# A change to a kernel

A Trainium2 kernel in raw Bass. Each change is traced through the code before it is run; then its result is given, and at the end why.

## The inputs

From the reference program:

~~~python
kernel_name = 'mk_cond_resid_d2_seqx_r2_b44e0b'
_drawn_inputs = setup_inputs
def setup_inputs(seed: int=0):
    np.random.seed(seed)
    _w = jnp.asarray
    def _rec_inputs():
        import jax
        import jax.numpy as jnp
        _rk = jax.random.key(seed)
        x = -0.000125 + 0.9999 * jax.random.normal(jax.random.fold_in(_rk, 1), (8, 512, 2048), jnp.float32)
        _lenS = 512 - jax.random.randint(jax.random.fold_in(_rk, 7), (8,), 0, max(1, 512 // 4) + 1, jnp.int32)
        _lenS2 = 512 - jax.random.randint(jax.random.fold_in(_rk, 8), (8,), 0, max(1, 512 // 4) + 1, jnp.int32)
        itok_B_3_7 = jax.random.randint(jax.random.fold_in(_rk, 11), (8,), 3, 8, jnp.int32)
        itok_B_0_15 = jax.random.randint(jax.random.fold_in(_rk, 12), (8,), 0, 16, jnp.int32)
        return (x, itok_B_3_7, itok_B_0_15)
    x, itok_B_3_7, itok_B_0_15 = _rec_inputs()
    def _L0_cond_setup():
        import jax, jax.numpy as jnp
        import numpy as np
        RANK = 16
        ALPHA = 16.0
        SCALING = ALPHA / RANK
        N_ADAPTERS = 8
        IN_F = 2048
        OUT_F = 2048
        BATCH = 4
        SEQ = 1024
        key = jax.random.key(seed)
        kx, ka, kb, ki = jax.random.split(key, 4)
        x = jax.random.normal(kx, (BATCH, SEQ, IN_F), dtype=jnp.float32)
        A = jax.random.normal(ka, (N_ADAPTERS, OUT_F, RANK), dtype=jnp.float32) * 0.02
        B = jax.random.normal(kb, (N_ADAPTERS, RANK, IN_F), dtype=jnp.float32) * 0.02
        adapter_ids = jax.random.randint(ki, (BATCH,), 0, N_ADAPTERS, dtype=jnp.int32)
        return {'x': x, 'A': A, 'B': B, 'adapter_ids': adapter_ids}
    _L0_cond_all = _L0_cond_setup()
    _L0_cond_in = {k: v for k, v in _L0_cond_all.items() if k in ('A', 'B')}
    del _L0_cond_all
    def _L1_cond_setup():
        import jax, jax.numpy as jnp
        import numpy as np
        SCALING = 16.0 / 16
        key = jax.random.key(seed)
        k1, k2, k3, k4, k5 = jax.random.split(key, 5)
        B, S, D_IN, D_OUT, R, N_ADPT = (8, 1024, 2048, 2048, 16, 16)
        x = jax.random.normal(k1, (B, S, D_IN), dtype=jnp.float32)
        adapter_indices = jax.random.randint(k2, (B,), 0, N_ADPT, dtype=jnp.int32)
        W = jax.random.normal(k3, (D_IN, D_OUT), dtype=jnp.float32) * 0.02
        lora_A = jax.random.normal(k4, (N_ADPT, D_IN, R), dtype=jnp.float32) * 0.02
        lora_B = jax.random.normal(k5, (N_ADPT, R, D_OUT), dtype=jnp.float32) * 0.02
        return {'x': x, 'adapter_indices': adapter_indices, 'W': W, 'lora_A': lora_A, 'lora_B': lora_B}
    _L1_cond_all = _L1_cond_setup()
    _L1_cond_in = {k: v for k, v in _L1_cond_all.items() if k in ('W', 'lora_A', 'lora_B')}
    del _L1_cond_all
    return {'x': x, 'itok_B_3_7': itok_B_3_7, 'itok_B_0_15': itok_B_0_15, 'L0_cond_A': _L0_cond_in['A'], 'L0_cond_B': _L0_cond_in['B'], 'L1_cond_W': _L1_cond_in['W'], 'L1_cond_lora_A': _L1_cond_in['lora_A'], 'L1_cond_lora_B': _L1_cond_in['lora_B']}
def setup_inputs(seed=0):
    import zlib
    import numpy as np
    out = dict(_drawn_inputs(seed))
    spreads = {}
    factors = {}
    for name, (base, spread) in spreads.items():
        noise = np.random.default_rng([zlib.crc32(name.encode()), seed]).standard_normal(out[name].shape)
        drawn = base * np.exp(spread * noise) if base else spread * noise
        out[name] = jnp.asarray(drawn.astype(out[name].dtype))
    for name, factor in factors.items():
        out[name] = (out[name] * factor).astype(out[name].dtype)
    return out
~~~

## The kernel

This version passes the check below. Lines that stand in the diff are not repeated here, as marked.

~~~python
from contextlib import ExitStack
import concourse.bass as bass
from concourse import mybir
F32 = mybir.dt.float32
F32R = mybir.dt.float32r
# ... lines 6 to 12 stand in the diff
    C = D // P
    N = xT.shape[3]
    HALF = C // 2
# ... lines 16 to 22 stand in the diff
        def pb(name, shape):
            return ctx.enter_context(nc.psum_tensor(name, shape, F32))
        def sem(name):
            return ctx.enter_context(nc.semaphore(name))
        h_hi = [sb(f"h_hi{i}", [P, C, N], F32R) for i in range(2)]
        h_lo = [sb(f"h_lo{i}", [P, C, N], F32R) for i in range(2)]
        w_raw = [sb(f"w_raw{i}", [P, C + 1, P]) for i in range(2)]
        w_hi = [sb(f"w_hi{i}", [P, C + 1, P], F32R) for i in range(2)]
        w_lo = [sb(f"w_lo{i}", [P, C, P], F32R) for i in range(2)]
# ... lines 32 to 39 stand in the diff
        xr_stk = sb("xr_stk", [P, N], F32R)
        y_out = [sb(f"y_out{i}", [P, N]) for i in range(2)]
# ... lines 42 to 78 stand in the diff
        @block.sync
        def _(sp):
            sp.dma_start(ids[:, 0, :], ids0).then_inc(ids_loaded, 16)
            sp.dma_start(ids[:, 1, :], ids1).then_inc(ids_loaded, 16)
            sp.wait_ge(ids_loaded, 32)
            def id0(b):
                return sp.value_load(ids[0:1, 0, bass.ds(b, 1)], min_val=0, max_val=NA0 - 1)
            def id1(b):
                return sp.value_load(ids[0:1, 1, bass.ds(b, 1)], min_val=0, max_val=NA1 - 1)
            def rows_rep(dst, src):
                return dst, src.unsqueeze(0).broadcast_to([REP, R, src.shape[-1]])
            def load_w(b, j, u, a1, first=False):
                if not first:
                    sp.wait_ge(w_lo_done, b * C + j - 1)
                sp.dma_start(w_raw[u][:, 0:C, :], W[bass.ds(j, 1), :, :, :].rearrange("a p c n -> (a p) c n")
                             ).then_inc(w_loaded[u], 16)
                dst, src = rows_rep(w_raw[u][:, C, :], B1[bass.ds(a1, 1), :, bass.ds(j * P, P)]
                                    .rearrange("a r n -> (a r) n"))
                sp.dma_start(dst, src).then_inc(w_loaded[u], 16)
            def load_x(bp, j, u, first=False):
                if not first:
                    sp.wait_ge(lo_done, bp * C + j - 1)
                sp.dma_start(xh[u][:, :, :], xT[bass.ds(bp * HALF + j, 1), :, :, :]
                             .rearrange("a p c n -> (a p) c n")).then_inc(x_loaded[u], 16)
            def load_a(bp, k, u, a0, first=False):
                if not first:
                    sp.wait_ge(a_lo_done, bp * HALF + k - 1)
# ... lines 106 to 137 stand in the diff
            def batch(b, prep=True, first=False):
# ... lines 139 to 145 stand in the diff
                        load_w(b, j, u, a1_now)
                    if kind == "x":
                        load_x(b + 1, j, u)
                    elif kind == "h":
                        load_a(b + 1, j - HALF, u, a0)
                    if not (first and isinstance(j, int) and j < 3):
                        store_y(b * C + j - 3, 1 - u)
                ahead = 2 if first else 0
                for jj in range(ahead):
                    for u in range(2):
                        slot(jj, u, "x")
                if prep:
# ... lines 158 to 164 stand in the diff
                else:
                    with sp.Fori(0, HALF) as jj:
                        for u in range(2):
                            slot(jj, u, None)
            batch(0, first=True)
            with sp.Fori(1, NB - 1) as b:
                batch(b)
            batch(NB - 1, prep=False)
# ... lines 173 to 244 stand in the diff
            batch(NB - 1, 1, prep=False)
        @block.vector
        def _(dve):
            def split_w(s, u):
                dve.wait_ge(w_hi_done, s + 1)
                dve.tensor_tensor(w_hi[u][P // 2:P, C, :], w_raw[u][P // 2:P, C, :],
# ... lines 251 to 287 stand in the diff
                dve.wait_ge(h_hi_done, n + 1)
                dve.tensor_tensor(h_lo[par][:, two(2 * k), :], xh[u][:, :, :],
# ... lines 290 to 300 stand in the diff
                                  ALU.add).then_inc(y_hi_added, 1)
                dve.wait_ge(y_hi_added, s + 1)
# ... lines 303 to 337 stand in the diff
                            split_w(b * C + j + 1, 1 - u)
                            finish_y(b, par, j, u)
# ... lines 340 to 373 stand in the diff
                last.then_inc(hd_done, 1)
            def main(b, par, j, u, chunks):
                for c in chunks:
                    if c == 0:
                        pe.wait_ge(w_lo_done, b * C + j + 1)
                    for w, h in ((w_hi, h_hi), (w_hi, h_lo), (w_lo, h_hi)):
# ... lines 380 to 422 stand in the diff
    from concourse.bass_utils import run_bass_kernel_spmd
    nb, n, d = x.shape
    c = d // P
    a0, b0, w, a1, b1 = (np.asarray(v) for v in (L0_cond_A, L0_cond_B, L1_cond_W, L1_cond_lora_A,
                                                 L1_cond_lora_B))
    r = a0.shape[2]
    laid = {
        "xT": np.asarray(x).transpose(0, 2, 1).reshape(nb, c // 2, 2, P, n).transpose(0, 1, 3, 2, 4)
                           .reshape(nb * c // 2, P, 2, n),
# ... lines 432 to 437 stand in the diff
        "B1": b1,
    }
    nc = bacc.Bacc("TRN2", target_bir_lowering=False, num_devices=1)
    arrays, args = {}, []
    for name in _INS:
        a = np.ascontiguousarray(laid[name])
        arrays[f"in_{name}"] = a
        args.append(nc.dram_tensor(f"in_{name}", a.shape, mybir.dt.from_np(a.dtype), kind="ExternalInput").ap())
    out = nc.dram_tensor("out_y", (nb * c, P, n), F32, kind="ExternalOutput").ap()
    lora_residual_program(nc, *args, out)
    got = run_bass_kernel_spmd(nc, [arrays], core_ids=[0]).results[0]["out_y"]
    return np.ascontiguousarray(got.reshape(nb, d, n).transpose(0, 2, 1))
~~~

## The check

Each version is built for the chip and then run in the instruction-level simulator with its race detector on. The run must end, and the outputs must be finite and agree with the reference within bounds. A version can fail by a data race, a semaphore race, a deadlock, NaN or inf, wrong values, a read of memory that it has not written, or a refusal by the build. The simulator fills memory that was never written with NaN and refuses most reads of bytes that still belong to an earlier tile. The race detector takes semaphore waits and drains, with what follows from them, as order. Queue order serves between TensorE's matmuls and transposes, except in the row-tile case below; on another engine it does not order a compute instruction's write after an earlier compute instruction's read, whatever the distance. It also counts as data races, when nothing orders them, two engines on one PSUM bank and 32-partition quadrant, reads included; two matmuls from different row tiles of one tiling mode into one bank and quadrant; and two Pool instructions in which different Q7 cores both read or both write the same 16 partitions, the cores being counted from each operand's start partition. A wait on an engine's compute instruction covers its earlier compute instructions. Most reads of SBUF or PSUM bytes last written under another tensor's name are refused, padding included.

## Change 1, to the kernel above

~~~diff
--- before.py
+++ after.py
@@ -6,7 +6,7 @@
 I32 = mybir.dt.int32
 ALU = mybir.AluOpType
 P = 128
-def lora_residual_program(nc, xT, ids0, ids1, A0, B0, W, A1, B1, yT):
+def lora_residual_program(nc, xT, ids0, ids1, A0, A0n, B0, W, A1, B1, yT):
     NB = ids0.shape[1]
     NA0, R, D = A0.shape
     NA1 = B1.shape[0]
@@ -16,7 +16,7 @@
     REP = P // R
     BANDS = 4
     BAND = P // BANDS
-    LEAD = 5
+    LEAD = 9
     with ExitStack() as ctx:
         def sb(name, shape, dt=F32):
             return ctx.enter_context(nc.sbuf_tensor(name, shape, dt))
@@ -32,8 +32,10 @@
         xh = [sb(f"xh{i}", [P, 2, N]) for i in range(2)]
         b_raw = sb("b_raw", [P, C, R])
         a1_raw = sb("a1_raw", [P, C, R])
-        b_stk = [sb(f"b_stk{i}", [P, 2, BANDS, 2, R], F32R) for i in range(2)]
-        a1_stk = [sb(f"a1_stk{i}", [P, 2, BANDS, 2, R], F32R) for i in range(2)]
+        a0_raw = sb("a0_raw", [P, C, R])
+        lr_stk = [sb(f"lr_stk{i}", [P, 2, 2, 2, 2, R], F32R) for i in range(2)]
+        a0_rep = [sb(f"a0_rep{i}", [P, 2, REP, R]) for i in range(2)]
+        g_stk = sb("g_stk", [P, 2, 2, 2, R], F32R)
         a_raw = [sb(f"a_raw{i}", [P, 2 * P]) for i in range(2)]
         a_stk = [sb(f"a_stk{i}", [P, 2 * P], F32R) for i in range(2)]
         bx_stk = sb("bx_stk", [P, N], F32R)
@@ -42,37 +44,43 @@
         ids = sb("ids", [1, 2, NB], I32)
         y_ps = [pb(f"y_ps{i}", [P, N]) for i in range(2)]
         hd_ps = pb("hd_ps", [P, 2, N])
-        bx_ps = pb("bx_ps", [P, N])
-        xr_ps = pb("xr_ps", [P, N])
+        lr_ps = pb("lr_ps", [P, N])
+        g_ps = pb("g_ps", [P, R])
         ids_loaded = sem("ids_loaded")
         w_loaded = [sem(f"w_loaded{i}") for i in range(2)]
         x_loaded = [sem(f"x_loaded{i}") for i in range(2)]
         a_loaded = [sem(f"a_loaded{i}") for i in range(2)]
         b_loaded = sem("b_loaded")
         a1_loaded = sem("a1_loaded")
+        a0_loaded = sem("a0_loaded")
         y_stored = [sem(f"y_stored{i}") for i in range(2)]
         w_hi_done = sem("w_hi_done")
         w_lo_done = sem("w_lo_done")
         main_done = sem("main_done")
         y_hi_added = sem("y_hi_added")
         y_done = sem("y_done")
-        b_hi_done = sem("b_hi_done")
+        a0_rep_done = sem("a0_rep_done")
+        lr_hi_done = sem("lr_hi_done")
         x_hi_done = sem("x_hi_done")
+        prep_mm_done = sem("prep_mm_done")
         a_hi_done = sem("a_hi_done")
         a_lo_done = sem("a_lo_done")
-        a1_hi_done = sem("a1_hi_done")
         x_joined = sem("x_joined")
         hd_done = sem("hd_done")
         h_added = sem("h_added")
         h_hi_done = sem("h_hi_done")
         lo_done = sem("lo_done")
-        prep_mm_done = sem("prep_mm_done")
+        g_hi_done = sem("g_hi_done")
+        g_lo_done = sem("g_lo_done")
         bx_hi_done = sem("bx_hi_done")
         bx_lo_done = sem("bx_lo_done")
+        bx_done = sem("bx_done")
+        xr_done = sem("xr_done")
         xr_hi_done = sem("xr_hi_done")
         xr_lo_done = sem("xr_lo_done")
-        bx_zeroed = sem("bx_zeroed")
-        xr_zeroed = sem("xr_zeroed")
+        xr_stacked = sem("xr_stacked")
+        lr_zeroed = sem("lr_zeroed")
+        g_zeroed = sem("g_zeroed")
         block = ctx.enter_context(nc.Block())
         def two(chunk):
             return bass.ds(chunk, 2)
@@ -106,32 +114,30 @@
                 dst, src = rows_rep(a_raw[u][:, :], A0[bass.ds(a0, 1), :, bass.ds(k * 2 * P, 2 * P)]
                                     .rearrange("a r n -> (a r) n"))
                 sp.dma_start(dst, src).then_inc(a_loaded[u], 16)
-            def load_b(bp, a0, first=False):
-                if not first:
-                    sp.wait_ge(lo_done, bp * C - HALF)
-                sp.dma_start(b_raw[:, :, :], B0[bass.ds(a0, 1), :, :, :].rearrange("a p c r -> (a p) c r")
-                             ).then_inc(b_loaded, 16)
-            def load_a1(bp, a1, first=False):
-                if not first:
-                    sp.wait_ge(lo_done, bp * C)
-                sp.dma_start(a1_raw[:, :, :], A1[bass.ds(a1, 1), :, :, :].rearrange("a p c r -> (a p) c r")
-                             ).then_inc(a1_loaded, 16)
+            def load_low_rank(bp, a0, a1, first=False):
+                if not first:
+                    sp.wait_ge(prep_mm_done, bp * HALF)
+                for dst, src, a, loaded in ((b_raw, B0, a0, b_loaded), (a1_raw, A1, a1, a1_loaded),
+                                            (a0_raw, A0n, a0, a0_loaded)):
+                    sp.dma_start(dst[:, :, :], src[bass.ds(a, 1), :, :, :].rearrange("a p c r -> (a p) c r")
+                                 ).then_inc(loaded, 16)
             def store_y(s, u):
                 sp.wait_ge(y_done, s + 1)
                 sp.dma_start(yT[bass.ds(s, 1), :, :].rearrange("a p n -> (a p) n"), y_out[u][:, :]
                              ).then_inc(y_stored[u], 16)
+            for u in range(2):
+                sp.sem_inc(y_stored[u], 1)
             a0, a1 = id0(0), id1(0)
-            load_b(0, a0, first=True)
+            load_low_rank(0, a0, a1, first=True)
             for u in range(2):
                 load_x(0, u, u, first=True)
-            load_a1(0, a1, first=True)
+            with sp.Fori(1, HALF // 2) as jj:
+                for u in range(2):
+                    load_x(0, 2 * jj + u, u)
+            for u in range(2):
+                load_w(0, u, u, a1, first=True)
             for u in range(2):
                 load_a(0, u, u, a0, first=True)
-            for u in range(2):
-                load_w(0, u, u, a1, first=True)
-            with sp.Fori(1, HALF // 2) as jj:
-                for u in range(2):
-                    load_x(0, 2 * jj + u, u)
             with sp.Fori(1, HALF // 2) as kk:
                 for u in range(2):
                     load_a(0, 2 * kk + u, u, a0)
@@ -139,7 +145,7 @@
                 a1_now = id1(b)
                 if prep:
                     a0, a1 = id0(b + 1), id1(b + 1)
-                    load_b(b + 1, a0)
+                    load_low_rank(b + 1, a0, a1)
                 def slot(jj, u, kind):
                     j = 2 * jj + u
                     if not (first and isinstance(j, int) and j < 2):
@@ -158,7 +164,6 @@
                     with sp.Fori(ahead, HALF // 2) as jj:
                         for u in range(2):
                             slot(jj, u, "x")
-                    load_a1(b + 1, a1)
                     with sp.Fori(HALF // 2, HALF) as jj:
                         for u in range(2):
                             slot(jj, u, "h")
@@ -173,72 +178,97 @@
             for s in range(NB * C - 3, NB * C):
                 store_y(s, s % 2)
             for u in range(2):
-                sp.wait_ge(y_stored[u], 16 * (NB * C // 2))
+                sp.wait_ge(y_stored[u], 16 * (NB * C // 2) + 1)
         @block.scalar
         def _(act):
             def split_w(s, u, first=False):
                 act.wait_ge(w_loaded[u], (s - u) * 16 + 32)
                 if not first:
-                    act.wait_ge(main_done, s - 1)
+                    act.wait_ge(main_done, s)
                 act.copy(w_hi[u][:, :, :], w_raw[u][:, :, :]).then_inc(w_hi_done, 1)
-            def split_cols(stk, raw, k, u, done):
-                act.copy(stk[u][:, :, :, 0, :],
-                         raw[:, two(k), :].unsqueeze(2).broadcast_to([P, 2, BANDS, R])).then_inc(done, 1)
             def x_step(bp, par, j, u, first=False):
-                q = bp * C + j
-                act.wait_ge(b_loaded, bp * 16 + 16)
-                if not first:
-                    act.wait_ge(prep_mm_done, q - 1)
-                split_cols(b_stk, b_raw, 2 * j, u, b_hi_done)
+                if not first:
+                    act.wait_ge(prep_mm_done, bp * HALF + j - 1)
+                for which, (raw, loaded) in enumerate(((b_raw, b_loaded), (a1_raw, a1_loaded))):
+                    act.wait_ge(loaded, bp * 16 + 16)
+                    last = act.copy(lr_stk[u][:, :, which, :, 0, :],
+                                    raw[:, two(2 * j), :].unsqueeze(2).broadcast_to([P, 2, 2, R]))
+                last.then_inc(lr_hi_done, 1)
+                act.wait_ge(a0_loaded, bp * 16 + 16)
+                act.copy(a0_rep[u][:, :, :, :],
+                         a0_raw[:, two(2 * j), :].unsqueeze(2).broadcast_to([P, 2, REP, R])
+                         ).then_inc(a0_rep_done, 1)
                 act.wait_ge(x_loaded[u], (bp * HALF + j - u) * 8 + 16)
                 act.copy(h_hi[par][:, two(2 * j), :], xh[u][:, :, :]).then_inc(x_hi_done, 1)
             def bx_split(bp):
-                act.wait_ge(prep_mm_done, bp * C + HALF)
-                act.copy(bx_stk[:, :], bx_ps[:, :]).then_inc(bx_hi_done, 1)
-            def h_step(bp, par, j, u):
-                q, k = bp * C + j, j - HALF
-                act.wait_ge(a_loaded[u], (bp * HALF + k - u) * 8 + 16)
-                act.wait_ge(prep_mm_done, q - 1)
+                act.wait_ge(prep_mm_done, (bp + 1) * HALF)
+                act.copy(bx_stk[0:P // 2, :], lr_ps[0:P // 2, :]).then_inc(bx_hi_done, 1)
+                act.copy(g_stk[:, 1, :, 0, :], g_ps[:, :].unsqueeze(1).broadcast_to([P, 2, R])
+                         ).then_inc(g_hi_done, 1)
+                act.wait_ge(bx_lo_done, bp + 1)
+                act.copy(bx_stk[P // 2:P, :], bx_stk[0:P // 2, :].bitcast(F32)).then_inc(bx_done, 1)
+            def a_split(bp, j, u, first=False):
+                n = bp * HALF + j - HALF
+                act.wait_ge(a_loaded[u], (n - u) * 8 + 16)
+                if not first:
+                    act.wait_ge(hd_done, n - 1)
                 act.copy(a_stk[u][:, :], a_raw[u][:, :]).then_inc(a_hi_done, 1)
-                act.wait_ge(a1_loaded, bp * 16 + 16)
-                split_cols(a1_stk, a1_raw, 2 * k, u, a1_hi_done)
+            def h_split(bp, par, j, u):
+                k = j - HALF
                 act.wait_ge(h_added, bp * HALF + k + 1)
                 act.copy(h_hi[par][:, two(2 * k), :], xh[u][:, :, :]).then_inc(h_hi_done, 1)
             def xr_split(b):
-                act.wait_ge(prep_mm_done, b * C + C)
-                act.wait_ge(main_done, b * C)
-                act.copy(xr_stk[:, :], xr_ps[:, :]).then_inc(xr_hi_done, 1)
+                act.wait_ge(xr_done, b + 1)
+                act.copy(xr_stk[P // 2:P, :], lr_ps[P // 2:P, :]).then_inc(xr_hi_done, 1)
+                act.wait_ge(xr_lo_done, b + 1)
+                act.copy(xr_stk[0:P // 2, :], xr_stk[P // 2:P, :].bitcast(F32)).then_inc(xr_stacked, 1)
             for u in range(2):
                 x_step(0, 0, u, u, first=True)
-            split_w(0, 0, first=True)
             with act.Fori(1, HALF // 2) as jj:
                 for u in range(2):
                     x_step(0, 0, 2 * jj + u, u)
+            for u in range(2):
+                split_w(u, u, first=True)
             bx_split(0)
-            with act.Fori(HALF // 2, HALF) as jj:
-                for u in range(2):
-                    h_step(0, 0, 2 * jj + u, u)
-            def batch(b, par, prep=True):
-                xr_split(b)
-                if prep:
-                    act.wait_ge(y_done, b * C)
-                    with act.Fori(0, HALF // 2) as jj:
-                        for u in range(2):
-                            j = 2 * jj + u
-                            split_w(b * C + j + 1, 1 - u)
-                            x_step(b + 1, 1 - par, j, u)
-                    bx_split(b + 1)
-                    with act.Fori(HALF // 2, HALF) as jj:
-                        for u in range(2):
-                            j = 2 * jj + u
-                            split_w(b * C + j + 1, 1 - u)
-                            h_step(b + 1, 1 - par, j, u)
-                else:
+            for u in range(2):
+                a_split(0, HALF + u, u, first=True)
+                h_split(0, 0, HALF + u, u)
+            xr_split(0)
+            with act.Fori(HALF // 2 + 1, HALF) as jj:
+                for u in range(2):
+                    a_split(0, 2 * jj + u, u)
+                    h_split(0, 0, 2 * jj + u, u)
+            def batch(b, par, prep=True, first=False):
+                def x_slot(j, u, w_split=True):
+                    if w_split:
+                        split_w(b * C + j + 1, 1 - u)
+                    x_step(b + 1, 1 - par, j, u)
+                if not first:
+                    xr_split(b)
+                    if prep:
+                        act.wait_ge(xr_lo_done, b + 1)
+                if not prep:
                     split_w(b * C + 1, 1)
                     with act.Fori(1, HALF) as jj:
                         for u in range(2):
                             split_w(b * C + 2 * jj + u, u)
-            with act.Fori(0, NB // 2 - 1) as pair:
+                    return
+                if first:
+                    x_slot(0, 0, w_split=False)
+                    x_slot(1, 1)
+                with act.Fori(1 if first else 0, HALF // 2) as jj:
+                    for u in range(2):
+                        x_slot(2 * jj + u, u)
+                bx_split(b + 1)
+                with act.Fori(HALF // 2, HALF) as jj:
+                    for u in range(2):
+                        j = 2 * jj + u
+                        a_split(b + 1, j, u)
+                        split_w(b * C + j + 1, 1 - u)
+                        h_split(b + 1, 1 - par, j, u)
+            batch(0, 0, first=True)
+            batch(1, 1)
+            with act.Fori(1, NB // 2 - 1) as pair:
                 for par in range(2):
                     batch(2 * pair + par, par)
             batch(NB - 2, 0)
@@ -251,37 +281,37 @@
                                   w_hi[u][P // 2:P, C, :].bitcast(F32), ALU.subtract)
                 dve.tensor_tensor(w_lo[u][:, :, :], w_raw[u][:, 0:C, :],
                                   w_hi[u][:, 0:C, :].bitcast(F32), ALU.subtract).then_inc(w_lo_done, 1)
-            def split_cols(stk, raw, k, u):
-                dve.tensor_tensor(stk[u][:, :, :, 1, :],
-                                  raw[:, two(k), :].unsqueeze(2).broadcast_to([P, 2, BANDS, R]),
-                                  stk[u][:, :, :, 0, :].bitcast(F32), ALU.subtract)
-            def split_bands(b, stk, ps, done, zeroed):
-                for band in (1, 3):
-                    rows = slice(band * BAND, (band + 1) * BAND)
-                    last = dve.tensor_tensor(stk[rows, :], ps[rows, :], stk[rows, :].bitcast(F32), ALU.subtract)
-                last.then_inc(done, 1)
-                dve.wait_ge(done, b + 1)
-                dve.memset(ps[:, :], 0.0).then_inc(zeroed, 1)
             def x_step(bp, par, j, u):
-                dve.wait_ge(b_hi_done, bp * HALF + j + 1)
-                split_cols(b_stk, b_raw, 2 * j, u)
+                dve.wait_ge(lr_hi_done, bp * HALF + j + 1)
+                for which, raw in enumerate((b_raw, a1_raw)):
+                    dve.tensor_tensor(lr_stk[u][:, :, which, :, 1, :],
+                                      raw[:, two(2 * j), :].unsqueeze(2).broadcast_to([P, 2, 2, R]),
+                                      lr_stk[u][:, :, which, :, 0, :].bitcast(F32), ALU.subtract)
                 dve.wait_ge(x_hi_done, bp * HALF + j + 1)
                 dve.tensor_tensor(h_lo[par][:, two(2 * j), :], xh[u][:, :, :],
                                   h_hi[par][:, two(2 * j), :].bitcast(F32), ALU.subtract).then_inc(lo_done, 1)
             def bx_split(bp):
                 dve.wait_ge(bx_hi_done, bp + 1)
-                split_bands(bp, bx_stk, bx_ps, bx_lo_done, bx_zeroed)
-            def h_step(bp, par, j, u):
+                dve.tensor_tensor(bx_stk[BAND:2 * BAND, :], lr_ps[BAND:2 * BAND, :],
+                                  bx_stk[BAND:2 * BAND, :].bitcast(F32), ALU.subtract).then_inc(bx_lo_done, 1)
+                dve.wait_ge(g_hi_done, bp + 1)
+                dve.tensor_tensor(g_stk[P // 2:P, 1, :, 0, :],
+                                  g_ps[P // 2:P, :].unsqueeze(1).broadcast_to([P // 2, 2, R]),
+                                  g_stk[P // 2:P, 1, :, 0, :].bitcast(F32), ALU.subtract).then_inc(g_lo_done, 1)
+                dve.wait_ge(g_lo_done, bp + 1)
+                dve.memset(g_ps[:, :], 0.0)
+            def join_x(bp, par, j, u):
                 k = j - HALF
-                n = bp * HALF + k
                 dve.wait_ge(lo_done, bp * C + HALF)
                 dve.tensor_tensor(xh[u][:, :, :], h_hi[par][:, two(2 * k), :].bitcast(F32),
                                   h_lo[par][:, two(2 * k), :].bitcast(F32), ALU.add).then_inc(x_joined, 1)
-                dve.wait_ge(a_hi_done, n + 1)
+            def a_split(bp, j, u):
+                dve.wait_ge(a_hi_done, bp * HALF + j - HALF + 1)
                 dve.tensor_tensor(a_stk[u][P // 2:P, :], a_raw[u][P // 2:P, :],
                                   a_stk[u][P // 2:P, :].bitcast(F32), ALU.subtract).then_inc(a_lo_done, 1)
-                dve.wait_ge(a1_hi_done, n + 1)
-                split_cols(a1_stk, a1_raw, 2 * k, u)
+            def h_split(bp, par, j, u):
+                k = j - HALF
+                n = bp * HALF + k
                 dve.wait_ge(x_joined, n + 1)
                 dve.wait_ge(hd_done, n + 1)
                 dve.tensor_tensor(xh[u][:, :, :], hd_ps[:, :, :], xh[u][:, :, :], ALU.add).then_inc(h_added, 1)
@@ -290,11 +320,14 @@
                                   h_hi[par][:, two(2 * k), :].bitcast(F32), ALU.subtract).then_inc(lo_done, 1)
             def xr_split(b):
                 dve.wait_ge(xr_hi_done, b + 1)
-                split_bands(b, xr_stk, xr_ps, xr_lo_done, xr_zeroed)
+                dve.tensor_tensor(xr_stk[3 * BAND:P, :], lr_ps[3 * BAND:P, :],
+                                  xr_stk[3 * BAND:P, :].bitcast(F32), ALU.subtract).then_inc(xr_lo_done, 1)
+                dve.wait_ge(xr_lo_done, b + 1)
+                dve.memset(lr_ps[:, :], 0.0).then_inc(lr_zeroed, 1)
             def finish_y(b, par, j, u):
                 s = b * C + j
                 dve.wait_ge(main_done, s + 1)
-                dve.wait_ge(y_stored[u], (s - u) * 8)
+                dve.wait_ge(y_stored[u], (s - u) * 8 + 1)
                 one = bass.ds(j, 1)
                 dve.tensor_tensor(y_out[u][:, :], y_ps[u][:, :],
                                   h_hi[par][:, one, :].rearrange("p a n -> p (a n)").bitcast(F32),
@@ -303,35 +336,37 @@
                 dve.tensor_tensor(y_out[u][:, :], y_out[u][:, :],
                                   h_lo[par][:, one, :].rearrange("p a n -> p (a n)").bitcast(F32),
                                   ALU.add).then_inc(y_done, 1)
-            dve.memset(bx_ps[:, :], 0.0).then_inc(bx_zeroed, 1)
-            dve.memset(xr_ps[:, :], 0.0).then_inc(xr_zeroed, 1)
+            dve.memset(g_ps[:, :], 0.0)
+            dve.memset(lr_ps[:, :], 0.0).then_inc(lr_zeroed, 1)
+            dve.memset(g_stk[:, :, :, :, :].bitcast(F32), 0.0).then_inc(g_zeroed, 1)
             for u in range(2):
                 x_step(0, 0, u, u)
-            split_w(0, 0)
             with dve.Fori(1, HALF // 2) as jj:
                 for u in range(2):
                     x_step(0, 0, 2 * jj + u, u)
+            for u in range(2):
+                split_w(u, u)
             bx_split(0)
-            with dve.Fori(HALF // 2, HALF) as jj:
-                for u in range(2):
-                    h_step(0, 0, 2 * jj + u, u)
-            def batch(b, par, prep=True):
-                xr_split(b)
-                if prep:
-                    with dve.Fori(0, HALF // 2) as jj:
-                        for u in range(2):
-                            j = 2 * jj + u
-                            split_w(b * C + j + 1, 1 - u)
-                            x_step(b + 1, 1 - par, j, u)
-                            finish_y(b, par, j, u)
-                    bx_split(b + 1)
-                    with dve.Fori(HALF // 2, HALF) as jj:
-                        for u in range(2):
-                            j = 2 * jj + u
-                            split_w(b * C + j + 1, 1 - u)
-                            h_step(b + 1, 1 - par, j, u)
-                            finish_y(b, par, j, u)
-                else:
+            for u in range(2):
+                a_split(0, HALF + u, u)
+                join_x(0, 0, HALF + u, u)
+                h_split(0, 0, HALF + u, u)
+            xr_split(0)
+            with dve.Fori(HALF // 2 + 1, HALF) as jj:
+                for u in range(2):
+                    j = 2 * jj + u
+                    a_split(0, j, u)
+                    join_x(0, 0, j, u)
+                    h_split(0, 0, j, u)
+            def batch(b, par, prep=True, first=False):
+                def x_slot(j, u, w_split=True):
+                    if w_split:
+                        split_w(b * C + j + 1, 1 - u)
+                    x_step(b + 1, 1 - par, j, u)
+                    finish_y(b, par, j, u)
+                if not first:
+                    xr_split(b)
+                if not prep:
                     with dve.Fori(0, HALF - 1) as jj:
                         for u in range(2):
                             j = 2 * jj + u
@@ -340,34 +375,57 @@
                     split_w(b * C + C - 1, 1)
                     for j in range(C - 2, C):
                         finish_y(b, par, j, j % 2)
-            with dve.Fori(0, NB // 2 - 1) as pair:
+                    return
+                if first:
+                    x_slot(0, 0, w_split=False)
+                    x_slot(1, 1)
+                with dve.Fori(1 if first else 0, HALF // 2) as jj:
+                    for u in range(2):
+                        x_slot(2 * jj + u, u)
+                bx_split(b + 1)
+                with dve.Fori(HALF // 2, HALF) as jj:
+                    for u in range(2):
+                        j = 2 * jj + u
+                        a_split(b + 1, j, u)
+                        join_x(b + 1, 1 - par, j, u)
+                        split_w(b * C + j + 1, 1 - u)
+                        h_split(b + 1, 1 - par, j, u)
+                        finish_y(b, par, j, u)
+            batch(0, 0, first=True)
+            batch(1, 1)
+            with dve.Fori(1, NB // 2 - 1) as pair:
                 for par in range(2):
                     batch(2 * pair + par, par)
             batch(NB - 2, 0)
             batch(NB - 1, 1, prep=False)
         @block.tensor
         def _(pe):
-            def bx_chunks(bp, par, j, u):
-                pe.wait_ge(bx_zeroed, bp + 1)
+            def low_rank_in(bp, par, j, u):
+                pe.wait_ge(lr_zeroed, bp + 1)
                 pe.wait_ge(lo_done, bp * C + j + 1)
-                accumulate(bx_ps, b_stk, par, 2 * j, u)
-            def xr_chunks(bp, par, j, u):
-                pe.wait_ge(xr_zeroed, bp + 1)
-                pe.wait_ge(lo_done, bp * C + j + 1)
-                accumulate(xr_ps, a1_stk, par, 2 * (j - HALF), u)
-            def accumulate(ps, stk, par, c0, u):
                 for c in range(2):
-                    cols = stk[u][:, c, :, :, :].rearrange("p a b r -> p (a b r)")
-                    for h in (h_hi[par], h_lo[par]):
-                        last = pe.matmul(ps[:, :], cols,
-                                         h[:, bass.ds(c0 + c, 1), :].rearrange("p a n -> p (a n)"),
-                                         start=False, stop=False, skip_group_check=True)
+                    cols = lr_stk[u][:, c, :, :, :, :].rearrange("p w d s r -> p (w d s r)")
+                    for x in (h_hi[par], h_lo[par]):
+                        pe.matmul(lr_ps[:, :], cols,
+                                  x[:, bass.ds(2 * j + c, 1), :].rearrange("p a n -> p (a n)"),
+                                  start=False, stop=False, skip_group_check=True)
+                pe.wait_ge(a0_rep_done, bp * HALF + j + 1)
+                for c in range(2):
+                    last = pe.matmul(g_ps[:, :], a0_rep[u][:, c, :, :].rearrange("p a r -> p (a r)"),
+                                     a1_raw[:, bass.ds(2 * j + c, 1), :].rearrange("p a r -> p (a r)"),
+                                     start=False, stop=False, skip_group_check=True)
                 last.then_inc(prep_mm_done, 1)
-            def h_delta(bp, j, u):
+            def low_rank_join(bp):
+                pe.wait_ge(bx_done, bp + 1)
+                pe.wait_ge(g_lo_done, bp + 1)
+                pe.matmul(lr_ps[:, :], g_stk[:, :, :, :, :].rearrange("p w d s r -> p (w d s r)"), bx_stk[:, :],
+                          start=False, stop=True, skip_group_check=True).then_inc(xr_done, 1)
+            def h_delta(bp, j, u, first=False):
                 n = bp * HALF + j - HALF
-                pe.wait_ge(bx_lo_done, bp + 1)
+                pe.wait_ge(bx_done, bp + 1)
                 pe.wait_ge(a_lo_done, n + 1)
-                pe.wait_ge(h_added, n)
+                if not first:
+                    pe.wait_ge(h_added, n)
                 for c in range(2):
                     last = pe.matmul(hd_ps[:, c, :], a_stk[u][:, c * P:(c + 1) * P], bx_stk[:, :],
                                      start=True, stop=True)
@@ -380,43 +438,61 @@
                         pe.matmul(y_ps[u][:, :], w[u][:, c, :], h[par][:, c, :],
                                   start=(c == 0 and w is w_hi and h is h_hi), stop=False)
             def low_rank_out(b, u):
-                pe.wait_ge(xr_lo_done, b + 1)
+                pe.wait_ge(xr_stacked, b + 1)
                 pe.matmul(y_ps[u][:, :], w_hi[u][:, C, :], xr_stk[:, :], start=False, stop=True
                           ).then_inc(main_done, 1)
-            def batch(b, par, prep=True):
-                if prep:
-                    for jj0, jj1, kind in ((0, HALF // 2, "x"), (HALF // 2, HALF, "h")):
-                        with pe.Fori(jj0, jj1) as jj:
-                            for u in range(2):
-                                j = 2 * jj + u
-                                if kind == "x":
-                                    main(b, par, j, u, range(C))
-                                    low_rank_out(b, u)
-                                    bx_chunks(b + 1, 1 - par, j, u)
-                                else:
-                                    main(b, par, j, u, range(LEAD))
-                                    h_delta(b + 1, j, u)
-                                    main(b, par, j, u, range(LEAD, C))
-                                    low_rank_out(b, u)
-                                    xr_chunks(b + 1, 1 - par, j, u)
-                else:
+            def slot(b, par, j, u):
+                main(b, par, j, u, range(C - 2))
+                pe.wait_ge(lo_done, (b + 1) * C)
+                main(b, par, j, u, range(C - 2, C))
+                low_rank_out(b, u)
+            def batch(b, par, prep=True, first=False):
+                if not first:
+                    pe.wait_ge(lo_done, (b + 1) * C - 1)
+                if not prep:
                     with pe.Fori(0, HALF) as jj:
                         for u in range(2):
-                            main(b, par, 2 * jj + u, u, range(C))
-                            low_rank_out(b, u)
+                            slot(b, par, 2 * jj + u, u)
+                    return
+                if first:
+                    for done, steps in ((2, (0, 1)), (3, (2, 3))):
+                        slot(b, par, done, done % 2)
+                        for j in steps:
+                            low_rank_in(b + 1, 1 - par, j, j % 2)
+                with pe.Fori(2 if first else 0, HALF // 2) as jj:
+                    for u in range(2):
+                        slot(b, par, 2 * jj + u, u)
+                        low_rank_in(b + 1, 1 - par, 2 * jj + u, u)
+                with pe.Fori(HALF // 2, HALF) as jj:
+                    for u in range(2):
+                        j = 2 * jj + u
+                        main(b, par, j, u, range(LEAD))
+                        h_delta(b + 1, j, u)
+                        main(b, par, j, u, range(LEAD, C))
+                        low_rank_out(b, u)
+                low_rank_join(b + 1)
+            pe.sem_inc(main_done, 1)
             with pe.Fori(0, HALF // 2) as jj:
                 for u in range(2):
-                    bx_chunks(0, 0, 2 * jj + u, u)
-            with pe.Fori(HALF // 2, HALF) as jj:
-                for u in range(2):
-                    h_delta(0, 2 * jj + u, u)
-                    xr_chunks(0, 0, 2 * jj + u, u)
-            with pe.Fori(0, NB // 2 - 1) as pair:
+                    low_rank_in(0, 0, 2 * jj + u, u)
+            low_rank_join(0)
+            h_delta(0, HALF, 0, first=True)
+            for k in range(HALF):
+                if k + 1 < HALF:
+                    h_delta(0, HALF + k + 1, (k + 1) % 2)
+                pe.wait_ge(lo_done, HALF + k + 1)
+                for u in range(2):
+                    main(0, 0, u, u, (2 * k, 2 * k + 1))
+            for u in range(2):
+                low_rank_out(0, u)
+            batch(0, 0, first=True)
+            batch(1, 1)
+            with pe.Fori(1, NB // 2 - 1) as pair:
                 for par in range(2):
                     batch(2 * pair + par, par)
             batch(NB - 2, 0)
             batch(NB - 1, 1, prep=False)
-_INS = ["xT", "ids0", "ids1", "A0", "B0", "W", "A1", "B1"]
+_INS = ["xT", "ids0", "ids1", "A0", "A0n", "B0", "W", "A1", "B1"]
 def kernel(x, itok_B_3_7, itok_B_0_15, L0_cond_A, L0_cond_B, L1_cond_W, L1_cond_lora_A, L1_cond_lora_B):
     import numpy as np
     import concourse.bacc as bacc
@@ -432,6 +508,7 @@
         "ids0": np.asarray(itok_B_3_7).reshape(1, nb),
         "ids1": np.asarray(itok_B_0_15).reshape(1, nb),
         "A0": a0.transpose(0, 2, 1),
+        "A0n": a0.reshape(-1, c, P, r).transpose(0, 2, 1, 3),
         "B0": b0.reshape(-1, r, c, P).transpose(0, 3, 2, 1),
         "W": w.reshape(c, P, c, P).transpose(2, 1, 0, 3),
         "A1": a1.reshape(-1, c, P, r).transpose(0, 2, 1, 3),
~~~

### Trace

1. The diff, in order:
- Signature: new input `A0n`; `LEAD` goes from 5 to 9.
- Buffers: `b_stk`/`a1_stk` become `lr_stk`; `a0_raw`, `a0_rep`, `g_stk` are added. `bx_ps`/`xr_ps` become `lr_ps` and `g_ps`.
- Semaphores: `a0_loaded`, `a0_rep_done`, `lr_*`, `g_*`, `bx_done`, `xr_done`, `xr_stacked` are new.
- SP: `load_low_rank` replaces `load_b`/`load_a1`; `sp.sem_inc(y_stored[u], 1)`; prologue loads reordered; final wait gets +1.
- ACT: `split_w` waits `main_done` at s instead of s - 1; x, h, bx and xr steps rewritten; the first two w splits move into the prologue.
- DVE: the same regrouping; `finish_y` waits `y_stored[u]` at `(s - u) * 8 + 1`; its `main_done` wait line stays as context.
- PE: `low_rank_in`, `low_rank_join`, new prologue computing slots 0 and 1 of batch 0, `pe.sem_inc(main_done, 1)`.
- Host: `A0n` laid out.

2. Shapes and space. D = 2048, C = 16, HALF = 8, R = 16, REP = 8, N = 512. `lr_stk` is 2·2·2·2·16 = 256 elements per partition, the same size as one old stack. `a0_rep` is 2·8·16·4 = 1 KiB per copy, `a0_raw` 1 KiB, `g_stk` 512 B; with one stack pair (2 KiB) gone, growth is about 1.5 KiB. PSUM: y_ps takes 2 banks, hd_ps 2, lr_ps 1, g_ps 1, so 6 of 8. `A0n` is `[NA0, P, C, R]`, matching `src[bass.ds(a,1)]` as `p c r`. Closed.

3. First writers. `g_stk[:, 0]` is only zeroed by the DVE memset; `g_stk[:, 1, :, 0, :]` is then written by ACT. Could ACT write before the memset? ACT `bx_split` waits `prep_mm_done` 8, which comes from matmuls waiting on `lo_done`, a later DVE increment. The memset is covered. `bx_stk` lower half: ACT copy of 0:64, DVE subtract on 32:64, `bx_lo_done`, then ACT copies 0:64 to 64:128 and increments `bx_done`. All 128 rows are written before PE reads. `xr_stk` mirrors this with `xr_stacked`.

4. lr_ps and g_ps. `low_rank_in` waits `lr_zeroed` at bp + 1. For bp = 0 the initial memsets of g_ps then lr_ps precede the increment. For bp = 1, `xr_split(0)` follows `bx_split(0)` on DVE, so the g_ps memset is covered too. The matmuls use start=False over zeroed data, the idiom the Trainium skill's PSUM page gives for trn2. `low_rank_join` waits `bx_done` and `g_lo_done`, so both readers of lr_ps have finished. No conflict there.

5. `y_stored` counts. SP adds 1 to each. `finish_y` for s = 0 waits 1; for s = 2 waits 17 = 16 + 1, one whole store; the last wait is 16·64 + 1 = 1025. A store issues only after `y_done`, which follows the earlier wait, so partial increments cannot meet a lower wait wrongly. The shift is consistent with every consumer.

6. `main_done` counts. PE executes `pe.sem_inc(main_done, 1)` before any matmul; each `low_rank_out` adds one. After slot s completes, the value is 1 + (s + 1) = s + 2. ACT `split_w(s)` overwrites `w_hi[u]`, last read by slot s - 2, whose completion gives s. Its line `act.wait_ge(main_done, s)` fits: split_w(2) waits 2, reached after slot 0. So the bias of one is taken up here.

7. The other consumer is `finish_y`: `dve.wait_ge(main_done, s + 1)`. With the bias, s + 1 is reached when slot s - 1 completes, not slot s. For s = 0 the wait is 1, already met by the `sem_inc`. For s = 1 it is 2, met by `low_rank_out(0, 0)`. In the middle, s = 40 waits 41, reached by slot 39; at the end s = 127 waits 128, reached by slot 126. Is slot s held back from the read by some other wait?

8. Case s = 0. DVE `x_slot(0, 0, w_split=False)` runs `x_step(1, 1, 0, 0)`, then `finish_y(0, ...)`. The x_step waits `lr_hi_done` 9 and `x_hi_done` 9. ACT gets there through `prep_mm_done` 7 and an x load that waits `lo_done` 15. DVE's own h_split of batch 0 waited `hd_done` 8, that is h_delta(0, 15), which PE issues at k = 6. PE's matmuls into y_ps[0] for k = 6 and k = 7 and `low_rank_out(0, 0)` come after it, and k = 7 even needs `lo_done` 16. None of these waits covers them. `y_stored` 1 is met by SP.

9. Does a later slot fare better? At s = 4, DVE does split_w(5), waiting `w_hi_done` 6, which ACT gives after `main_done` 5, meaning slot 3 complete. x_step(1, ..., 4) waits on ACT at `prep_mm_done` 11, from low_rank_in(2), issued before slot 4. So DVE reads y_ps[0] while slot 4 accumulates into it. In the h half, `hd_done` comes from an h_delta placed inside main, after `range(LEAD)`; chunks 9 to 15 follow it, still unordered with the read.

10. The effect: `finish_y` reads `y_ps[u][:, :]` with DVE while TensorE writes the same bank and quadrants. The Trainium skill's PSUM page treats a VectorE read against a TensorE write in one bank and quadrant as a collision the hardware does not arbitrate. The check counts it as a data race.

11. Remaining places. Reuse of y_ps by slot s waits `w_lo_done` s + 1, from split_w(s), which DVE issues after finish_y(s - 2); that closes. Deadlock: slot 2 needs split_w(2), which needs `main_done` 2 and finish_y(0) ahead of it, all available; slot 3's split_w(3) sits before x_step 2, ahead of low_rank_in(2). No cycle appears. `load_low_rank(1)` waits `prep_mm_done` 8, covering the a1_raw matmul reads.

12. Weighing: the early `finish_y` wait is present at every slot from the first and no other wait repairs it. Partial sums would also give wrong values, but the unordered accesses to y_ps come first. The forecast is a data race on y_ps between VectorE and TensorE.

Verdict before the run: it fails with a data race (chance of passing: 4 in 100).

### Result

The version failed with a data race.

~~~text
PsumBankConflict: PSUM bank conflict (core 0): DVE READ(y_ps0) and the earlier PE WRITE(y_ps0) both use PSUM bank 0, partitions 0-31, and nothing orders them: the earlier instruction is PE instruction #155 and engine DVE is only synchronized with PE instructions through #137.
Prior Instruction I-3537 :  PE Matmult out=[dt.float32@y_ps0_set:[[512, 128], [1, 512]]] in=[dt.float32r@h_hi0_set+7680:[[8192, 128], [1, 512]], dt.float32r@w_lo0_set+1920:[[2048, 128], [1, 128]]] start_tensor_calc=False stop_tensor_calc=False tile_size=(128, 128) tile_position=(0, 0) 
Current Instruction I-2039 : DVE TensorTensor wait:S[y_stored0]>=1 out=[dt.float32@y_out0_set:[[512, 128], [1, 512]]] in=[dt.float32@y_ps0_set:[[512, 128], [1, 512]], dt.float32@h_hi0_set:[[8192, 128], [1, 512]]] op=AluOpType.add  update:S[y_hi_added]++1
~~~

## Trying a fix

Steps 7 and 8 found this fault. The DVE read waits `y_stored0` >= 1; the unordered PE write #155 takes offsets 7680 and 1920, chunk 15 of slot 0. `finish_y` must count the initial `sem_inc`: `s + 2`.

~~~diff
--- before.py
+++ after.py
@@ -327,5 +327,5 @@
             def finish_y(b, par, j, u):
                 s = b * C + j
-                dve.wait_ge(main_done, s + 1)
+                dve.wait_ge(main_done, s + 2)
                 dve.wait_ge(y_stored[u], (s - u) * 8 + 1)
                 one = bass.ds(j, 1)
~~~

Slot s leaves `main_done` at s + 2, so the read now follows `low_rank_out` of its own slot; slot 127 gives 129, the last value waited for. The later wait adds no cycle: slot s needs `split_w(s)`, which DVE issues before `finish_y(s - 1)`. ACT's wait at s already fits the bias. What remains is a race or wrong values in the regrouped low-rank path, hidden by the early stop. Chance of passing: 90 in 100.

The patched version passed the check.

The run confirms the cause and the forecast, and shows no second fault behind the first; the patched version was not run on a chip. The patch cures the fault: each `finish_y` now waits for its own slot. It gives up only the early read, which was never valid, and keeps the initial `sem_inc` and the rest of the change.

## Why change 1 failed

The rule is in the Trainium skill's PSUM page: a VectorE read and a TensorE write on one bank and quadrant at the same time are not arbitrated and raise `PSUM_COLLISION`. Even without overlap in time the read could return an unfinished sum, so a chip would be harmed whenever the read comes early (not run).

Before the change `main_done` had no initial increment, so `s + 1` in `finish_y` meant that slot s was complete.

The trace in hindsight. The forecast was right, by the real cause. Steps 6 and 7 decided it: the bias of one is taken up in `split_w` and left out of `finish_y`. Step 8's s = 0 case is the reported pair.

Its claim about coverage recounts exactly. Before h_delta(0, 15) ends, PE issues 48 matmuls of `low_rank_in`, 1 of the join, 16 of `h_delta` and 72 of `main` for k = 0 to 5, which makes 137. The 12 of k = 6 and the first 6 of k = 7 then reach 155.

Step 12 is too wide where it says that no other wait repairs the early one. For slot 2, DVE's `x_step(1, 1, 2, 0)` waits for ACT's `lr_hi_done` 11, which ACT gives after `prep_mm_done` 9, and PE reaches that count with the `low_rank_in` that it issues after slot 2, so this one read was ordered. Slots 0 and 4, which steps 8 and 9 take, have no such wait.

Step 1 has a slip that decides nothing: ACT's `split_w(0)` already stood in the prologue, and only `split_w(1)` moves into it.

Step 11's absence of deadlock could not be judged from the failing run, which stopped at the first conflict; the patched version ran to its end.

To carry over. When a change gives a semaphore an initial increment, list every wait on that semaphore and check that each threshold moved by the same amount, or that another wait orders what it guarded; here one consumer was shifted and the other was left as an unchanged context line.
